# A change to a kernel

A Trainium2 kernel in Tile for eight cores. Each change is traced through the code before it is run; then its result is given, and at the end why.

## The inputs

From the reference program:

~~~python
kernel_name = 'mk_prb_d1_jaxref_r4_b4c94a'
~~~

The reference program's inputs, by name, type and shape, before any split over the cores:

~~~text
L0_attn_x: bfloat16 [4, 2048, 256]
L0_attn_Wq: bfloat16 [256, 256]
L0_attn_bq: bfloat16 [256]
L0_attn_Wk: bfloat16 [256, 256]
L0_attn_bk: bfloat16 [256]
L0_attn_Wv: bfloat16 [256, 256]
L0_attn_bv: bfloat16 [256]
L0_attn_Wp: bfloat16 [256, 256]
L0_attn_bp: bfloat16 [256]
L0_attn_bias_table: bfloat16 [499, 16]
L0_attn_temperature: bfloat16 [1]
L0_ffn_w1: bfloat16 [1024, 256]
L0_ffn_b1: bfloat16 [1024]
L0_ffn_w2: bfloat16 [256, 1024]
L0_ffn_b2: bfloat16 [256]
~~~

## The kernel

This version passes the check below.

~~~python
import numpy as np
import concourse.bass as bass
import concourse.tile as tile
from concourse import mybir
FP = mybir.dt.float32
BF = mybir.dt.bfloat16
ALU = mybir.AluOpType
ACTF = mybir.ActivationFunctionType
AX = mybir.AxisListType
ET = mybir.EngineType
NTOK = 2048
EMB = 256
NH = 16
NHG = 4
NT = 16
WLEN = 768
SLOTS = 3
def input_shard_spec():
    return {"L0_attn_x": (("core_a", "core_b"), None, None)}
def kernel(tc, ins, outs):
    nc = tc.nc
    out = outs[0]
    pid = nc.partition_id()
    half = pid % 2
    ident_np = np.eye(128, dtype=np.float32)
    ident_d = nc.inline_tensor(ident_np, name="ident_c")
    flip_d = nc.inline_tensor(np.ascontiguousarray(ident_np[::-1]), name="flip_c")
    scr = nc.dram_tensor("bias_scr", [NH, WLEN], BF)
    scr2 = nc.dram_tensor("bias_scr2", [NH, 512], BF)
    from contextlib import ExitStack
    with ExitStack() as st:
        con = st.enter_context(tc.sbuf_pool(name="con", bufs=1))
        wk = st.enter_context(tc.sbuf_pool(name="wk", bufs=2))
        pp = st.enter_context(tc.sbuf_pool(name="pp", bufs=4))
        w1p = st.enter_context(tc.sbuf_pool(name="w1p", bufs=1))
        dr = st.enter_context(tc.tile_pool(name="dr", bufs=1, space=bass.MemoryType.DRAM))
        ps_s = st.enter_context(tc.psum_pool(name="ps_s", bufs=2))
        ps_a = st.enter_context(tc.psum_pool(name="ps_a", bufs=1))
        ps_m = st.enter_context(tc.psum_pool(name="ps_m", bufs=1))
        st.enter_context(tc.manual_schedule(engines={ET.Activation}))
        nc.scalar.preload_act_table_set("natural_log_exp_and_others")
        xo = con.tile([128, NT, EMB], BF, name="xo")
        xv = ins["L0_attn_x"][0].rearrange("(i two p) c -> two p i c", two=2, p=128)
        own = xv[bass.ds(half, 1)].rearrange("o p i c -> (o p) i c")
        oth = xv[bass.ds(1 - half, 1)].rearrange("o p i c -> (o p) i c")
        nc.sync.dma_start(out=xo[:, 0:2], in_=own[:, 0:2])
        nc.sync.dma_start(out=xo[:, 2:4], in_=own[:, 2:4])
        wraw = {}
        def load_w(nm):
            t = con.tile([128, 2, EMB], BF, name="raw" + nm)
            nc.scalar.dma_start(out=t[:], in_=ins["L0_attn_" + nm].rearrange("(k p) c -> p k c", p=128))
            wraw[nm] = t
        load_w("Wk")
        load_w("Wq")
        identf = con.tile([128, 128], FP, name="identf")
        nc.scalar.dma_start(out=identf[:], in_=ident_d[:, :])
        brow = con.tile([1, 3, NH, 32], BF, name="brow")
        nc.vector.memset(brow[:], 0.0)
        nc.vector.memset(brow[:, 1, :, 16:17], 1.0)
        tmp1 = con.tile([128, 1], BF, name="tmp1")
        nc.scalar.dma_start(out=tmp1[:], in_=ins["L0_attn_temperature"][:].partition_broadcast(128))
        with nc.allow_non_contiguous_dma(reason="padded bias rows"):
            for k, nm in enumerate(("bq", "bk", "bv")):
                nc.scalar.dma_start(out=brow[:, k, :, 0:16], in_=ins["L0_attn_" + nm].rearrange("(o h d) -> o h d", o=1, d=16))
        nc.sync.dma_start(out=xo[:, 4:8], in_=own[:, 4:8])
        load_w("Wv")
        nc.sync.dma_start(out=xo[:, 8:12], in_=oth[:, 0:4])
        nc.sync.dma_start(out=xo[:, 12:16], in_=oth[:, 4:8])
        wpad = {}
        for nm in ("Wk", "Wq"):
            t = con.tile([128, 2, NH, 32], BF, name="pad" + nm)
            nc.gpsimd.memset(t[:], 0.0)
            wpad[nm] = t
        ident = con.tile([128, 128], BF, name="ident")
        nc.vector.tensor_copy(ident[:], identf[:])
        epsb = con.tile([128, 1], FP, name="epsb")
        nc.vector.memset(epsb[:], 1e-5)
        one1 = con.tile([1, 1], BF, name="one1")
        nc.vector.memset(one1[:], 1.0)
        vt = con.tile([128, NT, NH, 32], BF, name="vt")
        for c in range(4):
            nc.gpsimd.memset(vt[:, 4 * c:4 * c + 4, :, 16:32], 1.0)
        flipf = con.tile([128, 128], FP, name="flipf")
        flip = con.tile([128, 128], BF, name="flip")
        tab = con.tile([128, 4, NH], BF, name="tab")
        nc.gpsimd.memset(tab[:], 0.0)
        wp_pad = con.tile([128, NHG, EMB], BF, name="wp_pad")
        nc.gpsimd.memset(wp_pad[:], 0.0)
        w1n = con.tile([128, 8, EMB], BF, name="w1n")
        w2n = con.tile([128, 2, 1024], BF, name="w2n")
        bpb = con.tile([128, EMB], BF, name="bpb")
        b2b = con.tile([128, EMB], BF, name="b2b")
        b1b = con.tile([128, 8], BF, name="b1b")
        def late_loads():
            nc.sync.dma_start(out=flipf[:], in_=flip_d[:, :])
            tv = ins["L0_attn_bias_table"]
            nc.sync.dma_start(out=tab[:, 0:3, :], in_=tv[0:384, :].rearrange("(k p) h -> p k h", p=128))
            nc.sync.dma_start(out=tab[0:115, 3, :], in_=tv[384:499, :])
            nc.vector.tensor_copy(flip[:], flipf[:])
        def later_loads():
            nc.sync.dma_start(out=w1n[:], in_=ins["L0_ffn_w1"].rearrange("(t p) c -> p t c", p=128))
            nc.sync.dma_start(out=w2n[:], in_=ins["L0_ffn_w2"].rearrange("(t p) c -> p t c", p=128))
            wpv = ins["L0_attn_Wp"].rearrange("(g j d) c -> j d g c", j=4, d=16)
            for j in range(4):
                nc.sync.dma_start(out=wp_pad[32 * j:32 * j + 16, :, :], in_=wpv[j])
            nc.sync.dma_start(out=bpb[:], in_=ins["L0_attn_bp"][:].partition_broadcast(128))
            nc.sync.dma_start(out=b2b[:], in_=ins["L0_ffn_b2"][:].partition_broadcast(128))
            with nc.allow_non_contiguous_dma(reason="tiny"):
                nc.sync.dma_start(out=b1b[:], in_=ins["L0_ffn_b1"].rearrange("(t p) -> p t", p=128))
        late_loads()
        sc = con.tile([128, 1], FP, name="sc")
        bqk = con.tile([128, 3, NHG], FP, name="bqk")
        bv_b = con.tile([128, NHG], BF, name="bv_b")
        def small_consts():
            nc.vector.tensor_scalar(sc[:], tmp1[:], 0.1, 10.0, op0=ALU.max, op1=ALU.min)
            nc.vector.reciprocal(sc[:], sc[:])
            nc.vector.tensor_scalar_mul(sc[:], sc[:], 1.0 / 16.0)
            for nm in ("Wk", "Wq"):
                nc.scalar.copy(wpad[nm][:, :, :, 0:16], wraw[nm][:].rearrange("p k (h d) -> p k h d", d=16))
            pbias = ps_m.tile([128, 3, NHG], FP, name="M")
            for k in range(3):
                for g in range(NHG):
                    nc.tensor.matmul(pbias[:, k, g:g + 1], brow[:, k, 4 * g:4 * g + 4, :].rearrange("o h d -> o (h d)"), one1[:], start=True, stop=True)
            nc.vector.tensor_copy(bqk[:], pbias[:])
            nc.vector.tensor_copy(bv_b[:], pbias[:, 2, :])
        mv = con.tile([128, NT, 2], FP, name="mv")
        rstd = con.tile([128, NT], FP, name="rstd")
        xnT = con.tile([128, 2, NTOK], BF, name="xnT")
        kT = con.tile([128, NHG, NTOK], BF, name="kT")
        qT = con.tile([128, NHG, 1024], BF, name="qT")
        def ln_stats(c):
            for i in range(4 * c, 4 * c + 4):
                bs = wk.tile([128, 6], FP, name="bs")
                nc.vector.bn_stats(bs[:], xo[:, i, :])
                nc.vector.bn_aggr(mv[:, i, :], bs[:])
            s = slice(4 * c, 4 * c + 4)
            nc.scalar.activation(rstd[:, s], mv[:, s, 1], ACTF.Ln, bias=epsb[:])
            nc.scalar.activation(rstd[:, s], rstd[:, s], ACTF.Exp, scale=-0.5)
        def ln_apply(c):
            xn = wk.tile([128, 4, EMB], BF, name="xn")
            for i in range(4 * c, 4 * c + 4):
                eng = nc.vector if c == 0 else nc.gpsimd
                eng.tensor_scalar(xn[:, i - 4 * c, :], xo[:, i, :], mv[:, i, 0:1], rstd[:, i:i + 1], op0=ALU.subtract, op1=ALU.mult)
            for k in range(2):
                pt = ps_m.tile([128, 512], BF, name="M")
                for ii in range(4):
                    nc.tensor.transpose(pt[:, 128 * ii:128 * ii + 128], xn[:, ii, 128 * k:128 * k + 128], ident[:])
                if c == 0 and k == 1:
                    nc.scalar.copy(xnT[:, k, 512 * c:512 * c + 512], pt[:])
                else:
                    nc.vector.tensor_copy(xnT[:, k, 512 * c:512 * c + 512], pt[:])
        def proj_k(c, g, pool=None):
            p = (pool or ps_m).tile([128, 512], FP, name="S" if pool is ps_s else "M")
            for k in range(2):
                nc.tensor.matmul(p[:], wpad["Wk"][:, k, 4 * g:4 * g + 4, :].rearrange("p h d -> p (h d)"), xnT[:, k, 512 * c:512 * c + 512], start=(k == 0), stop=(k == 1))
            nc.vector.tensor_scalar_add(kT[:, g, 512 * c:512 * c + 512], p[:], bqk[:, 1, g:g + 1])
        def proj_q(c, g, pool=None):
            p = (pool or ps_m).tile([128, 512], FP, name="S" if pool is ps_s else "M")
            for k in range(2):
                nc.tensor.matmul(p[:], wpad["Wq"][:, k, 4 * g:4 * g + 4, :].rearrange("p h d -> p (h d)"), xnT[:, k, 512 * c:512 * c + 512], start=(k == 0), stop=(k == 1))
            nc.vector.tensor_scalar(qT[:, g, 512 * c:512 * c + 512], p[:], bqk[:, 0, g:g + 1], sc[:], op0=ALU.add, op1=ALU.mult)
        def proj_v(i):
            p = ps_m.tile([128, EMB], FP, name="M")
            for k in range(2):
                nc.tensor.matmul(p[:], xnT[:, k, 128 * i:128 * i + 128], wraw["Wv"][:, k, :], start=(k == 0), stop=(k == 1))
            nc.vector.tensor_copy(vt[:, i, :, 0:16], p[:].rearrange("p (h d) -> p h d", d=16))
        def chunk_rest(c):
            proj_k(c, 0)
            if c == 0:
                proj_q(0, 0)
            for i in range(4 * c, 4 * c + 4):
                proj_v(i)
        ln_stats(0)
        small_consts()
        ln_apply(0)
        proj_k(0, 0, ps_s)
        proj_q(0, 0, ps_s)
        ln_stats(1)
        ln_stats(2)
        for i in range(4):
            proj_v(i)
        biasT = con.tile([128, 4, NH, 128], BF, name="biasT")
        wext = con.tile([NH, WLEN], FP, name="wext")
        whl = con.tile([NH, WLEN], BF, name="whl")
        t498 = con.tile([NH, 1], FP, name="t498")
        def bias_prep():
            pb = ps_m.tile([NH, 512], BF, name="M")
            for k in range(4):
                nc.tensor.transpose(pb[:, 128 * k:128 * k + 128], tab[:, k, :], ident[:])
            nc.gpsimd.memset(wext[:], 0.0)
            nc.vector.tensor_copy(t498[:], pb[:, 498:499])
            nc.vector.tensor_scalar(wext[:, 0:499], pb[:, 0:499], t498[:], sc[0:NH, :], op0=ALU.subtract, op1=ALU.mult)
            nc.vector.tensor_copy(whl[:], wext[:])
            nc.sync.dma_start(out=scr[:, :], in_=whl[:])
            nc.sync.dma_start(out=scr2[:, :], in_=whl[:, bass.ds(half * 256, 512)])
            sa, sb = scr[:, :], scr2[:, :]
            for blk in range(4):
                if blk < 2:
                    src = bass.AP(sa.tensor, 128 * (1 + 2 * blk), [[1, 128], [WLEN, NH], [1, 128]])
                else:
                    src = bass.AP(sb.tensor, 256 * (blk - 2), [[1, 128], [512, NH], [1, 128]])
                nc.sync.dma_start(out=biasT[:, blk], in_=src)
        KORD = [0, 1, 2, 3, 4, 5, 8, 9, 10, 11, 12, 13, 6, 7, 14, 15]
        BIAS = {(6, 0): 1, (7, 0): 0, (7, 1): 1, (14, 0): 3, (15, 0): 2, (15, 1): 3}
        alpha1 = con.tile([128, 8], FP, name="alpha1")
        b1 = con.tile([128, 8], FP, name="b1")
        w1T = con.tile([128, 2, 1024], BF, name="w1T")
        w2T = con.tile([128, 8, EMB], BF, name="w2T")
        al2 = con.tile([128, EMB], FP, name="al2")
        hT = con.tile([128, 8, 1024], BF, name="hT")
        base = con.tile([128, 8, EMB], FP, name="base")
        cb = con.tile([128, EMB], FP, name="cb")
        def ffn_prep():
            nc.vector.tensor_copy(b1[:], b1b[:])
            nc.vector.tensor_reduce(alpha1[:], w1n[:], axis=AX.X, op=ALU.add, apply_absolute_value=True)
            nc.vector.tensor_scalar_mul(alpha1[:], alpha1[:], 1.0 / EMB)
            sg = w1p.tile([128, 8, EMB], BF, name="sg")
            sl = w1p.tile([128, 8, EMB], BF, name="sl")
            nc.vector.tensor_scalar(sg[:], w1n[:], 0.0, None, op0=ALU.is_gt)
            nc.vector.tensor_scalar(sl[:], w1n[:], 0.0, None, op0=ALU.is_lt)
            nc.vector.tensor_sub(sg[:], sg[:], sl[:])
            for k in range(2):
                for q in range(2):
                    pt = ps_m.tile([128, 512], BF, name="M")
                    for t in range(4):
                        nc.tensor.transpose(pt[:, 128 * t:128 * t + 128], sg[:, 4 * q + t, 128 * k:128 * k + 128], ident[:])
                    nc.vector.tensor_copy(w1T[:, k, 512 * q:512 * q + 512], pt[:])
            w2r = w1p.tile([128, 8, EMB], BF, name="w2r")
            for q in range(4):
                pt = ps_m.tile([128, 2, EMB], BF, name="M")
                for t in range(2):
                    for d in range(2):
                        nc.tensor.transpose(pt[:, t, 128 * d:128 * d + 128], w2n[:, d, 128 * (2 * q + t):128 * (2 * q + t) + 128], ident[:])
                nc.vector.tensor_copy(w2r[:, 2 * q:2 * q + 2, :], pt[:])
            sg2 = w1p.tile([128, 8, EMB], BF, name="sg")
            sl2 = w1p.tile([128, 8, EMB], BF, name="sl")
            nc.vector.tensor_scalar(sg2[:], w2r[:], 0.0, None, op0=ALU.is_gt)
            nc.vector.tensor_scalar(sl2[:], w2r[:], 0.0, None, op0=ALU.is_lt)
            nc.vector.tensor_sub(w2T[:], sg2[:], sl2[:])
            ab = w1p.tile([128, 8, EMB], BF, name="sg")
            nc.vector.tensor_mul(ab[:], w2T[:], w2r[:])
            ones = con.tile([128, 128], BF, name="ones")
            nc.vector.memset(ones[:], 1.0 / 1024.0)
            pa = ps_m.tile([128, EMB], FP, name="M")
            for t in range(8):
                nc.tensor.matmul(pa[:], ones[:], ab[:, t, :], start=(t == 0), stop=(t == 7))
            nc.vector.tensor_copy(al2[:], pa[:])
            bvr = con.tile([128, NHG, 128], BF, name="bvr")
            nc.vector.tensor_copy(bvr[:], bv_b[:].unsqueeze(2).to_broadcast([128, NHG, 128]))
            pc = ps_m.tile([128, EMB], FP, name="M")
            for g in range(NHG):
                nc.tensor.matmul(pc[:], bvr[:, g, :], wp_pad[:, g, :], start=(g == 0), stop=(g == NHG - 1))
            nc.vector.tensor_add(cb[:], pc[:], bpb[:])
            nc.vector.tensor_add(cb[:], cb[:], b2b[:])
        def ffn_up():
            for t in range(8):
                p = ps_s.tile([128, 2, 512], FP, name="S")
                for c in range(2):
                    for k in range(2):
                        nc.tensor.matmul(p[:, c, :], w1T[:, k, 128 * t:128 * t + 128], xnT[:, k, 512 * c:512 * c + 512], start=(k == 0), stop=(k == 1))
                nc.scalar.activation(hT[:, t, :].rearrange("p (c f) -> p c f", c=2), p[:], ACTF.Gelu, bias=b1[:, t:t + 1], scale=alpha1[:, t:t + 1])
        def ffn_down():
            for i in range(8):
                p = ps_m.tile([128, EMB], FP, name="M")
                for t in range(8):
                    nc.tensor.matmul(p[:], hT[:, t, 128 * i:128 * i + 128], w2T[:, t, :], start=(t == 0), stop=(t == 7))
                xb = wk.tile([128, EMB], FP, name="xb")
                nc.gpsimd.tensor_tensor(xb[:], xo[:, i, :], cb[:], op=ALU.add)
                nc.vector.tensor_mul(base[:, i, :], p[:], al2[:])
                nc.gpsimd.tensor_tensor(base[:, i, :], base[:, i, :], xb[:], op=ALU.add)
        QB = [(0, 512), (512, 256), (768, 128), (896, 128)]
        attT = con.tile([128, NHG, 1024], BF, name="attT")
        ob = con.tile([128, 8, EMB], BF, name="ob")
        mask = [16 + (i % 16) for i in range(32)]
        units = []
        for bi, (q0, qw) in enumerate(QB):
            m = 512 // qw
            for g in range(NHG):
                for kg in range(NT // m):
                    for j in range(4):
                        units.append((bi, g, kg, j))
        state = {}
        def finish_head_group(bi, g):
            q0, qw = QB[bi]
            acc = state.pop((bi, g))
            accs = wk.tile([128, 512], FP, name="accs")
            nc.vector.tensor_copy(accs[:, 0:qw], acc[:, 0:qw])
            den = wk.tile([128, 512], FP, name="den")
            nc.vector.stream_shuffle(den[:, 0:qw], accs[:, 0:qw], mask)
            nc.vector.reciprocal(den[:, 0:qw], den[:, 0:qw])
            nc.vector.tensor_mul(attT[:, g, q0:q0 + qw], accs[:, 0:qw], den[:, 0:qw])
        def finish_block(bi):
            q0, qw = QB[bi]
            i0, n = q0 // 128, qw // 128
            for i in range(i0, i0 + n):
                p = ps_m.tile([128, EMB], FP, name="M")
                for g in range(NHG):
                    nc.tensor.matmul(p[:], attT[:, g, 128 * i:128 * i + 128], wp_pad[:, g, :], start=(g == 0), stop=(g == NHG - 1))
                nc.vector.tensor_add(ob[:, i, :], p[:], base[:, i, :])
            mine = ob[:, i0:i0 + n, :].rearrange("p i c -> p (i c)")
            every = dr.tile([128, 8, n * EMB], BF, name="every%d" % bi)
            with tc.collective(replica_groups=[list(range(8))], shared_outs=[every[:]], sems=1) as cc:
                (recv,) = cc.sems
                inc = cc.remote_dma_broadcast_einops(every[:], mine, remote_sem=recv, repeat="R p f -> S p R f")
                cc.wait_inc(recv, inc, acquire=[every[:]])
            ov = out.rearrange("b (i two p) c -> p b two i c", two=2, p=128)
            ev = every[:].rearrange("p (b two) (i c) -> p b two i c", two=2, c=EMB)
            for b in range(4):
                for t in range(2):
                    nc.sync.dma_start(out=ov[:, b, t, i0:i0 + n, :], in_=ev[:, b, t])
        def attn_tile(tu):
            S = ps_s.tile([128, SLOTS, 512], FP, name="S")
            P = pp.tile([128, SLOTS, 512], BF, name="P")
            n = len(tu)
            for z in range(4):
                for s, (bi, g, kg, j) in enumerate(tu):
                    q0, qw = QB[bi]
                    m = 512 // qw
                    if z >= m:
                        continue
                    r = slice(32 * j, 32 * j + 32)
                    kt = KORD[kg * m + z]
                    nc.tensor.matmul(S[:, s, z * qw:(z + 1) * qw], kT[r, g, 128 * kt:128 * kt + 128], qT[r, g, q0:q0 + qw], start=True, stop=True, tile_position=(32 * j, 0))
            for s, (bi, g, kg, j) in enumerate(tu):
                q0, qw = QB[bi]
                m = 512 // qw
                for z in range(m):
                    kt = KORD[kg * m + z]
                    for il in range(2):
                        if (kt, il) in BIAS and q0 <= 128 * il < q0 + qw:
                            a = z * qw + 128 * il - q0
                            nc.tensor.matmul(S[:, s, a:a + 128], flip[:], biasT[:, BIAS[(kt, il)], 4 * g + j, :], start=False, stop=True, skip_group_check=True)
            nc.scalar.activation(P[:, 0:n, :], S[:, 0:n, :], ACTF.Exp)
            for s, (bi, g, kg, j) in enumerate(tu):
                q0, qw = QB[bi]
                m = 512 // qw
                if (bi, g) not in state:
                    state[(bi, g)] = ps_a.tile([128, 512], FP, name="acc")
                acc = state[(bi, g)]
                for z in range(m):
                    kt = KORD[kg * m + z]
                    nc.tensor.matmul(acc[32 * j:32 * j + 32, 0:qw], vt[:, kt, 4 * g + j, :], P[:, s, z * qw:(z + 1) * qw], start=(kg * m + z == 0), stop=(kg * m + z == NT - 1), tile_position=(0, 32 * j))
                if kg == NT // m - 1 and j == 3:
                    finish_head_group(bi, g)
                    if g == NHG - 1:
                        finish_block(bi)
        tiles = [units[i:i + SLOTS] for i in range(0, len(units), SLOTS)]
        for ti, tu in enumerate(tiles):
            if ti == 0:
                ln_apply(1)
                chunk_rest(1)
                bias_prep()
                later_loads()
                ln_apply(2)
            if ti == 4:
                ln_stats(3)
                chunk_rest(2)
            if ti == 8:
                ln_apply(3)
                chunk_rest(3)
            if ti == 16:
                for g in range(1, NHG):
                    for c in range(4):
                        proj_k(c, g)
                    proj_q(0, g)
                for g in range(NHG):
                    proj_q(1, g)
                ffn_prep()
            if ti == 43:
                ffn_up()
                ffn_down()
            attn_tile(tu)
~~~

## The check

Each version is built for the chip and then run in the instruction-level simulator with its race detector on. The run must end, and the outputs must be finite and agree with the reference within bounds. A version can fail by a data race, a semaphore race, a deadlock, NaN or inf, wrong values, a read of memory that it has not written, or a refusal by the build. The simulator fills memory that was never written with NaN and refuses most reads of bytes that still belong to an earlier tile. Tile gives a tile its slot at its first write; tiles of one tag take their slots in the order in which the code first writes them, while other ready work may be reordered; a deadlock over slots is found when the kernel is built.

## Change 1, to the kernel above

~~~diff
--- before.py
+++ after.py
@@ -2,6 +2,7 @@
 import concourse.bass as bass
 import concourse.tile as tile
 from concourse import mybir
+from contextlib import ExitStack
 FP = mybir.dt.float32
 BF = mybir.dt.bfloat16
 ALU = mybir.AluOpType
@@ -15,6 +16,10 @@
 NT = 16
 WLEN = 768
 SLOTS = 3
+QB = [(0, 512), (512, 256), (768, 128), (896, 128)]
+KORD = [0, 1, 2, 3, 4, 5, 8, 9, 10, 11, 12, 13, 6, 7, 14, 15]
+BIAS = {(6, 0): 1, (7, 0): 0, (7, 1): 1, (14, 0): 3, (15, 0): 2, (15, 1): 3}
+GELU_AT = 41
 def input_shard_spec():
     return {"L0_attn_x": (("core_a", "core_b"), None, None)}
 def kernel(tc, ins, outs):
@@ -27,7 +32,6 @@
     flip_d = nc.inline_tensor(np.ascontiguousarray(ident_np[::-1]), name="flip_c")
     scr = nc.dram_tensor("bias_scr", [NH, WLEN], BF)
     scr2 = nc.dram_tensor("bias_scr2", [NH, 512], BF)
-    from contextlib import ExitStack
     with ExitStack() as st:
         con = st.enter_context(tc.sbuf_pool(name="con", bufs=1))
         wk = st.enter_context(tc.sbuf_pool(name="wk", bufs=2))
@@ -37,7 +41,7 @@
         ps_s = st.enter_context(tc.psum_pool(name="ps_s", bufs=2))
         ps_a = st.enter_context(tc.psum_pool(name="ps_a", bufs=1))
         ps_m = st.enter_context(tc.psum_pool(name="ps_m", bufs=1))
-        st.enter_context(tc.manual_schedule(engines={ET.Activation}))
+        st.enter_context(tc.manual_schedule(engines={ET.Activation, ET.PE, ET.DVE, ET.Pool}))
         nc.scalar.preload_act_table_set("natural_log_exp_and_others")
         xo = con.tile([128, NT, EMB], BF, name="xo")
         xv = ins["L0_attn_x"][0].rearrange("(i two p) c -> two p i c", two=2, p=128)
@@ -46,57 +50,59 @@
         nc.sync.dma_start(out=xo[:, 0:2], in_=own[:, 0:2])
         nc.sync.dma_start(out=xo[:, 2:4], in_=own[:, 2:4])
         wraw = {}
-        def load_w(nm):
+        def load_w(nm, eng):
             t = con.tile([128, 2, EMB], BF, name="raw" + nm)
-            nc.scalar.dma_start(out=t[:], in_=ins["L0_attn_" + nm].rearrange("(k p) c -> p k c", p=128))
+            eng.dma_start(out=t[:], in_=ins["L0_attn_" + nm].rearrange("(k p) c -> p k c", p=128))
             wraw[nm] = t
-        load_w("Wk")
-        load_w("Wq")
+        load_w("Wk", nc.scalar)
+        load_w("Wq", nc.scalar)
         identf = con.tile([128, 128], FP, name="identf")
         nc.scalar.dma_start(out=identf[:], in_=ident_d[:, :])
         brow = con.tile([1, 3, NH, 32], BF, name="brow")
-        nc.vector.memset(brow[:], 0.0)
-        nc.vector.memset(brow[:, 1, :, 16:17], 1.0)
+        nc.gpsimd.memset(brow[:], 0.0)
+        nc.gpsimd.memset(brow[:, 1, :, 16:17], 1.0)
         tmp1 = con.tile([128, 1], BF, name="tmp1")
-        nc.scalar.dma_start(out=tmp1[:], in_=ins["L0_attn_temperature"][:].partition_broadcast(128))
         with nc.allow_non_contiguous_dma(reason="padded bias rows"):
-            for k, nm in enumerate(("bq", "bk", "bv")):
-                nc.scalar.dma_start(out=brow[:, k, :, 0:16], in_=ins["L0_attn_" + nm].rearrange("(o h d) -> o h d", o=1, d=16))
-        nc.sync.dma_start(out=xo[:, 4:8], in_=own[:, 4:8])
-        load_w("Wv")
+            for k, nm in enumerate(("bq", "bk")):
+                nc.sync.dma_start(out=brow[:, k, :, 0:16], in_=ins["L0_attn_" + nm].rearrange("(o h d) -> o h d", o=1, d=16))
+            nc.sync.dma_start(out=tmp1[:], in_=ins["L0_attn_temperature"][:].partition_broadcast(128))
+            nc.sync.dma_start(out=xo[:, 4:8], in_=own[:, 4:8])
+            load_w("Wv", nc.sync)
+            nc.sync.dma_start(out=brow[:, 2, :, 0:16], in_=ins["L0_attn_bv"].rearrange("(o h d) -> o h d", o=1, d=16))
         nc.sync.dma_start(out=xo[:, 8:12], in_=oth[:, 0:4])
+        tab = con.tile([128, 4, NH], BF, name="tab")
+        nc.gpsimd.memset(tab[:], 0.0)
+        tv = ins["L0_attn_bias_table"]
+        nc.sync.dma_start(out=tab[:, 0:3, :], in_=tv[0:384, :].rearrange("(k p) h -> p k h", p=128))
+        nc.sync.dma_start(out=tab[0:115, 3, :], in_=tv[384:499, :])
         nc.sync.dma_start(out=xo[:, 12:16], in_=oth[:, 4:8])
+        flipf = con.tile([128, 128], FP, name="flipf")
+        nc.sync.dma_start(out=flipf[:], in_=flip_d[:, :])
         wpad = {}
         for nm in ("Wk", "Wq"):
             t = con.tile([128, 2, NH, 32], BF, name="pad" + nm)
             nc.gpsimd.memset(t[:], 0.0)
             wpad[nm] = t
-        ident = con.tile([128, 128], BF, name="ident")
-        nc.vector.tensor_copy(ident[:], identf[:])
         epsb = con.tile([128, 1], FP, name="epsb")
         nc.vector.memset(epsb[:], 1e-5)
         one1 = con.tile([1, 1], BF, name="one1")
         nc.vector.memset(one1[:], 1.0)
+        ones = con.tile([128, 128], BF, name="ones")
+        nc.vector.memset(ones[:], 1.0 / 1024.0)
         vt = con.tile([128, NT, NH, 32], BF, name="vt")
-        for c in range(4):
-            nc.gpsimd.memset(vt[:, 4 * c:4 * c + 4, :, 16:32], 1.0)
-        flipf = con.tile([128, 128], FP, name="flipf")
+        nc.gpsimd.memset(vt[:, 0:4, :, 16:32], 1.0)
         flip = con.tile([128, 128], BF, name="flip")
-        tab = con.tile([128, 4, NH], BF, name="tab")
-        nc.gpsimd.memset(tab[:], 0.0)
+        ident = con.tile([128, 128], BF, name="ident")
         wp_pad = con.tile([128, NHG, EMB], BF, name="wp_pad")
-        nc.gpsimd.memset(wp_pad[:], 0.0)
         w1n = con.tile([128, 8, EMB], BF, name="w1n")
         w2n = con.tile([128, 2, 1024], BF, name="w2n")
         bpb = con.tile([128, EMB], BF, name="bpb")
         b2b = con.tile([128, EMB], BF, name="b2b")
         b1b = con.tile([128, 8], BF, name="b1b")
-        def late_loads():
-            nc.sync.dma_start(out=flipf[:], in_=flip_d[:, :])
-            tv = ins["L0_attn_bias_table"]
-            nc.sync.dma_start(out=tab[:, 0:3, :], in_=tv[0:384, :].rearrange("(k p) h -> p k h", p=128))
-            nc.sync.dma_start(out=tab[0:115, 3, :], in_=tv[384:499, :])
-            nc.vector.tensor_copy(flip[:], flipf[:])
+        sc = con.tile([128, 1], FP, name="sc")
+        bqk = con.tile([128, 3, NHG], FP, name="bqk")
+        bqs = con.tile([128, NHG], FP, name="bqs")
+        bv_b = con.tile([128, NHG], BF, name="bv_b")
         def later_loads():
             nc.sync.dma_start(out=w1n[:], in_=ins["L0_ffn_w1"].rearrange("(t p) c -> p t c", p=128))
             nc.sync.dma_start(out=w2n[:], in_=ins["L0_ffn_w2"].rearrange("(t p) c -> p t c", p=128))
@@ -107,90 +113,65 @@
             nc.sync.dma_start(out=b2b[:], in_=ins["L0_ffn_b2"][:].partition_broadcast(128))
             with nc.allow_non_contiguous_dma(reason="tiny"):
                 nc.sync.dma_start(out=b1b[:], in_=ins["L0_ffn_b1"].rearrange("(t p) -> p t", p=128))
-        late_loads()
-        sc = con.tile([128, 1], FP, name="sc")
-        bqk = con.tile([128, 3, NHG], FP, name="bqk")
-        bv_b = con.tile([128, NHG], BF, name="bv_b")
-        def small_consts():
-            nc.vector.tensor_scalar(sc[:], tmp1[:], 0.1, 10.0, op0=ALU.max, op1=ALU.min)
-            nc.vector.reciprocal(sc[:], sc[:])
-            nc.vector.tensor_scalar_mul(sc[:], sc[:], 1.0 / 16.0)
-            for nm in ("Wk", "Wq"):
-                nc.scalar.copy(wpad[nm][:, :, :, 0:16], wraw[nm][:].rearrange("p k (h d) -> p k h d", d=16))
-            pbias = ps_m.tile([128, 3, NHG], FP, name="M")
-            for k in range(3):
-                for g in range(NHG):
-                    nc.tensor.matmul(pbias[:, k, g:g + 1], brow[:, k, 4 * g:4 * g + 4, :].rearrange("o h d -> o (h d)"), one1[:], start=True, stop=True)
-            nc.vector.tensor_copy(bqk[:], pbias[:])
-            nc.vector.tensor_copy(bv_b[:], pbias[:, 2, :])
         mv = con.tile([128, NT, 2], FP, name="mv")
         rstd = con.tile([128, NT], FP, name="rstd")
         xnT = con.tile([128, 2, NTOK], BF, name="xnT")
         kT = con.tile([128, NHG, NTOK], BF, name="kT")
         qT = con.tile([128, NHG, 1024], BF, name="qT")
-        def ln_stats(c):
-            for i in range(4 * c, 4 * c + 4):
-                bs = wk.tile([128, 6], FP, name="bs")
-                nc.vector.bn_stats(bs[:], xo[:, i, :])
-                nc.vector.bn_aggr(mv[:, i, :], bs[:])
+        xns = {}
+        def st_tile(i):
+            bs = wk.tile([128, 6], FP, name="bs")
+            nc.vector.bn_stats(bs[:], xo[:, i, :])
+            nc.vector.bn_aggr(mv[:, i, :], bs[:])
+        def ln_rstd(c):
             s = slice(4 * c, 4 * c + 4)
             nc.scalar.activation(rstd[:, s], mv[:, s, 1], ACTF.Ln, bias=epsb[:])
             nc.scalar.activation(rstd[:, s], rstd[:, s], ACTF.Exp, scale=-0.5)
         def ln_apply(c):
-            xn = wk.tile([128, 4, EMB], BF, name="xn")
-            for i in range(4 * c, 4 * c + 4):
-                eng = nc.vector if c == 0 else nc.gpsimd
-                eng.tensor_scalar(xn[:, i - 4 * c, :], xo[:, i, :], mv[:, i, 0:1], rstd[:, i:i + 1], op0=ALU.subtract, op1=ALU.mult)
+            xns[c] = wk.tile([128, 4, EMB], BF, name="xn")
+            for z in range(4):
+                i = 4 * c + z
+                eng = nc.vector if (c == 0 and z != 3) else nc.gpsimd
+                eng.tensor_scalar(xns[c][:, z, :], xo[:, i, :], mv[:, i, 0:1], rstd[:, i:i + 1], op0=ALU.subtract, op1=ALU.mult)
+        def transp(c, pool, nm, split=False):
+            pt = pool.tile([128, 2, 512], BF, name=nm)
             for k in range(2):
-                pt = ps_m.tile([128, 512], BF, name="M")
-                for ii in range(4):
-                    nc.tensor.transpose(pt[:, 128 * ii:128 * ii + 128], xn[:, ii, 128 * k:128 * k + 128], ident[:])
-                if c == 0 and k == 1:
-                    nc.scalar.copy(xnT[:, k, 512 * c:512 * c + 512], pt[:])
-                else:
-                    nc.vector.tensor_copy(xnT[:, k, 512 * c:512 * c + 512], pt[:])
-        def proj_k(c, g, pool=None):
-            p = (pool or ps_m).tile([128, 512], FP, name="S" if pool is ps_s else "M")
+                for z in range(4):
+                    nc.tensor.transpose(pt[:, k, 128 * z:128 * z + 128], xns[c][:, z, 128 * k:128 * k + 128], ident[:])
+            cs = slice(512 * c, 512 * c + 512)
+            if split:
+                nc.vector.tensor_copy(xnT[:, 0, cs], pt[:, 0, :])
+                nc.scalar.copy(xnT[:, 1, cs], pt[:, 1, :])
+            else:
+                nc.vector.tensor_copy(xnT[:, :, cs], pt[:])
+        def proj_mm(p, nm, c, g):
             for k in range(2):
-                nc.tensor.matmul(p[:], wpad["Wk"][:, k, 4 * g:4 * g + 4, :].rearrange("p h d -> p (h d)"), xnT[:, k, 512 * c:512 * c + 512], start=(k == 0), stop=(k == 1))
+                nc.tensor.matmul(p, wpad[nm][:, k, 4 * g:4 * g + 4, :].rearrange("p h d -> p (h d)"), xnT[:, k, 512 * c:512 * c + 512], start=(k == 0), stop=(k == 1))
+        def proj_k(c, g):
+            p = ps_m.tile([128, 512], FP, name="M")
+            proj_mm(p[:], "Wk", c, g)
             nc.vector.tensor_scalar_add(kT[:, g, 512 * c:512 * c + 512], p[:], bqk[:, 1, g:g + 1])
-        def proj_q(c, g, pool=None):
-            p = (pool or ps_m).tile([128, 512], FP, name="S" if pool is ps_s else "M")
-            for k in range(2):
-                nc.tensor.matmul(p[:], wpad["Wq"][:, k, 4 * g:4 * g + 4, :].rearrange("p h d -> p (h d)"), xnT[:, k, 512 * c:512 * c + 512], start=(k == 0), stop=(k == 1))
+        def proj_q(c, g):
+            p = ps_m.tile([128, 512], FP, name="M")
+            proj_mm(p[:], "Wq", c, g)
             nc.vector.tensor_scalar(qT[:, g, 512 * c:512 * c + 512], p[:], bqk[:, 0, g:g + 1], sc[:], op0=ALU.add, op1=ALU.mult)
         def proj_v(i):
-            p = ps_m.tile([128, EMB], FP, name="M")
-            for k in range(2):
-                nc.tensor.matmul(p[:], xnT[:, k, 128 * i:128 * i + 128], wraw["Wv"][:, k, :], start=(k == 0), stop=(k == 1))
-            nc.vector.tensor_copy(vt[:, i, :, 0:16], p[:].rearrange("p (h d) -> p h d", d=16))
-        def chunk_rest(c):
-            proj_k(c, 0)
-            if c == 0:
-                proj_q(0, 0)
-            for i in range(4 * c, 4 * c + 4):
-                proj_v(i)
-        ln_stats(0)
-        small_consts()
-        ln_apply(0)
-        proj_k(0, 0, ps_s)
-        proj_q(0, 0, ps_s)
-        ln_stats(1)
-        ln_stats(2)
-        for i in range(4):
-            proj_v(i)
+            p = ps_m.tile([128, 2, EMB], FP, name="M")
+            for z in range(2):
+                for k in range(2):
+                    nc.tensor.matmul(p[:, z, :], xnT[:, k, 128 * (i + z):128 * (i + z) + 128], wraw["Wv"][:, k, :], start=(k == 0), stop=(k == 1))
+            nc.vector.tensor_copy(vt[:, i:i + 2, :, 0:16], p[:].rearrange("p z (h d) -> p z h d", d=16))
         biasT = con.tile([128, 4, NH, 128], BF, name="biasT")
         wext = con.tile([NH, WLEN], FP, name="wext")
         whl = con.tile([NH, WLEN], BF, name="whl")
         t498 = con.tile([NH, 1], FP, name="t498")
         def bias_prep():
+            nc.vector.tensor_copy(flip[:], flipf[:])
             pb = ps_m.tile([NH, 512], BF, name="M")
             for k in range(4):
                 nc.tensor.transpose(pb[:, 128 * k:128 * k + 128], tab[:, k, :], ident[:])
-            nc.gpsimd.memset(wext[:], 0.0)
             nc.vector.tensor_copy(t498[:], pb[:, 498:499])
-            nc.vector.tensor_scalar(wext[:, 0:499], pb[:, 0:499], t498[:], sc[0:NH, :], op0=ALU.subtract, op1=ALU.mult)
-            nc.vector.tensor_copy(whl[:], wext[:])
+            nc.vector.tensor_scalar(whl[:, 0:499], pb[:, 0:499], t498[:], sc[0:NH, :], op0=ALU.subtract, op1=ALU.mult)
             nc.sync.dma_start(out=scr[:, :], in_=whl[:])
             nc.sync.dma_start(out=scr2[:, :], in_=whl[:, bass.ds(half * 256, 512)])
             sa, sb = scr[:, :], scr2[:, :]
@@ -200,8 +181,6 @@
                 else:
                     src = bass.AP(sb.tensor, 256 * (blk - 2), [[1, 128], [512, NH], [1, 128]])
                 nc.sync.dma_start(out=biasT[:, blk], in_=src)
-        KORD = [0, 1, 2, 3, 4, 5, 8, 9, 10, 11, 12, 13, 6, 7, 14, 15]
-        BIAS = {(6, 0): 1, (7, 0): 0, (7, 1): 1, (14, 0): 3, (15, 0): 2, (15, 1): 3}
         alpha1 = con.tile([128, 8], FP, name="alpha1")
         b1 = con.tile([128, 8], FP, name="b1")
         w1T = con.tile([128, 2, 1024], BF, name="w1T")
@@ -210,65 +189,63 @@
         hT = con.tile([128, 8, 1024], BF, name="hT")
         base = con.tile([128, 8, EMB], FP, name="base")
         cb = con.tile([128, EMB], FP, name="cb")
-        def ffn_prep():
-            nc.vector.tensor_copy(b1[:], b1b[:])
-            nc.vector.tensor_reduce(alpha1[:], w1n[:], axis=AX.X, op=ALU.add, apply_absolute_value=True)
-            nc.vector.tensor_scalar_mul(alpha1[:], alpha1[:], 1.0 / EMB)
-            sg = w1p.tile([128, 8, EMB], BF, name="sg")
-            sl = w1p.tile([128, 8, EMB], BF, name="sl")
-            nc.vector.tensor_scalar(sg[:], w1n[:], 0.0, None, op0=ALU.is_gt)
-            nc.vector.tensor_scalar(sl[:], w1n[:], 0.0, None, op0=ALU.is_lt)
-            nc.vector.tensor_sub(sg[:], sg[:], sl[:])
+        sg = w1p.tile([128, 8, EMB], BF, name="sg")
+        sl = w1p.tile([128, 8, EMB], BF, name="sl")
+        w2r = w1p.tile([128, 8, EMB], BF, name="w2r")
+        bvr = con.tile([128, NHG, 128], BF, name="bvr")
+        def f_alpha(z):
+            s = slice(2 * z, 2 * z + 2)
+            nc.vector.tensor_reduce(alpha1[:, s], w1n[:, s, :], axis=AX.X, op=ALU.add, apply_absolute_value=True)
+            if z == 3:
+                nc.vector.tensor_scalar_mul(alpha1[:], alpha1[:], 1.0 / EMB)
+                nc.vector.tensor_copy(b1[:], b1b[:])
+        def f_sign(dst, src, z):
+            s = slice(4 * z, 4 * z + 4)
+            nc.vector.tensor_scalar(sg[:, s, :], src[:, s, :], 0.0, None, op0=ALU.is_gt)
+            nc.vector.tensor_scalar(sl[:, s, :], src[:, s, :], 0.0, None, op0=ALU.is_lt)
+            nc.vector.tensor_sub(dst[:, s, :], sg[:, s, :], sl[:, s, :])
+        def f_w1t(q):
+            pt = ps_m.tile([128, 2, 512], BF, name="M")
             for k in range(2):
-                for q in range(2):
-                    pt = ps_m.tile([128, 512], BF, name="M")
-                    for t in range(4):
-                        nc.tensor.transpose(pt[:, 128 * t:128 * t + 128], sg[:, 4 * q + t, 128 * k:128 * k + 128], ident[:])
-                    nc.vector.tensor_copy(w1T[:, k, 512 * q:512 * q + 512], pt[:])
-            w2r = w1p.tile([128, 8, EMB], BF, name="w2r")
-            for q in range(4):
-                pt = ps_m.tile([128, 2, EMB], BF, name="M")
-                for t in range(2):
-                    for d in range(2):
-                        nc.tensor.transpose(pt[:, t, 128 * d:128 * d + 128], w2n[:, d, 128 * (2 * q + t):128 * (2 * q + t) + 128], ident[:])
-                nc.vector.tensor_copy(w2r[:, 2 * q:2 * q + 2, :], pt[:])
-            sg2 = w1p.tile([128, 8, EMB], BF, name="sg")
-            sl2 = w1p.tile([128, 8, EMB], BF, name="sl")
-            nc.vector.tensor_scalar(sg2[:], w2r[:], 0.0, None, op0=ALU.is_gt)
-            nc.vector.tensor_scalar(sl2[:], w2r[:], 0.0, None, op0=ALU.is_lt)
-            nc.vector.tensor_sub(w2T[:], sg2[:], sl2[:])
-            ab = w1p.tile([128, 8, EMB], BF, name="sg")
-            nc.vector.tensor_mul(ab[:], w2T[:], w2r[:])
-            ones = con.tile([128, 128], BF, name="ones")
-            nc.vector.memset(ones[:], 1.0 / 1024.0)
+                for t in range(4):
+                    nc.tensor.transpose(pt[:, k, 128 * t:128 * t + 128], sg[:, 4 * q + t, 128 * k:128 * k + 128], ident[:])
+            nc.vector.tensor_copy(w1T[:, :, 512 * q:512 * q + 512], pt[:])
+        def f_w2t(q):
+            pt = ps_m.tile([128, 4, EMB], BF, name="M")
+            for t in range(4):
+                for d in range(2):
+                    nc.tensor.transpose(pt[:, t, 128 * d:128 * d + 128], w2n[:, d, 128 * (4 * q + t):128 * (4 * q + t) + 128], ident[:])
+            nc.vector.tensor_copy(w2r[:, 4 * q:4 * q + 4, :], pt[:])
+        def f_abs(z):
+            s = slice(4 * z, 4 * z + 4)
+            nc.vector.tensor_mul(sg[:, s, :], w2T[:, s, :], w2r[:, s, :])
+        def f_al2():
             pa = ps_m.tile([128, EMB], FP, name="M")
             for t in range(8):
-                nc.tensor.matmul(pa[:], ones[:], ab[:, t, :], start=(t == 0), stop=(t == 7))
+                nc.tensor.matmul(pa[:], ones[:], sg[:, t, :], start=(t == 0), stop=(t == 7))
             nc.vector.tensor_copy(al2[:], pa[:])
-            bvr = con.tile([128, NHG, 128], BF, name="bvr")
+        def f_cb():
             nc.vector.tensor_copy(bvr[:], bv_b[:].unsqueeze(2).to_broadcast([128, NHG, 128]))
             pc = ps_m.tile([128, EMB], FP, name="M")
             for g in range(NHG):
                 nc.tensor.matmul(pc[:], bvr[:, g, :], wp_pad[:, g, :], start=(g == 0), stop=(g == NHG - 1))
             nc.vector.tensor_add(cb[:], pc[:], bpb[:])
             nc.vector.tensor_add(cb[:], cb[:], b2b[:])
-        def ffn_up():
+            for i in range(8):
+                nc.gpsimd.tensor_tensor(base[:, i, :], xo[:, i, :], cb[:], op=ALU.add)
+        def f_up(t):
+            p = ps_s.tile([128, 2, 512], FP, name="S")
+            for c in range(2):
+                for k in range(2):
+                    nc.tensor.matmul(p[:, c, :], w1T[:, k, 128 * t:128 * t + 128], xnT[:, k, 512 * c:512 * c + 512], start=(k == 0), stop=(k == 1))
+            nc.scalar.activation(hT[:, t, :].rearrange("p (c f) -> p c f", c=2), p[:], ACTF.Gelu, bias=b1[:, t:t + 1], scale=alpha1[:, t:t + 1])
+        def f_down(i):
+            p = ps_m.tile([128, EMB], FP, name="M")
             for t in range(8):
-                p = ps_s.tile([128, 2, 512], FP, name="S")
-                for c in range(2):
-                    for k in range(2):
-                        nc.tensor.matmul(p[:, c, :], w1T[:, k, 128 * t:128 * t + 128], xnT[:, k, 512 * c:512 * c + 512], start=(k == 0), stop=(k == 1))
-                nc.scalar.activation(hT[:, t, :].rearrange("p (c f) -> p c f", c=2), p[:], ACTF.Gelu, bias=b1[:, t:t + 1], scale=alpha1[:, t:t + 1])
-        def ffn_down():
-            for i in range(8):
-                p = ps_m.tile([128, EMB], FP, name="M")
-                for t in range(8):
-                    nc.tensor.matmul(p[:], hT[:, t, 128 * i:128 * i + 128], w2T[:, t, :], start=(t == 0), stop=(t == 7))
-                xb = wk.tile([128, EMB], FP, name="xb")
-                nc.gpsimd.tensor_tensor(xb[:], xo[:, i, :], cb[:], op=ALU.add)
-                nc.vector.tensor_mul(base[:, i, :], p[:], al2[:])
-                nc.gpsimd.tensor_tensor(base[:, i, :], base[:, i, :], xb[:], op=ALU.add)
-        QB = [(0, 512), (512, 256), (768, 128), (896, 128)]
+                nc.tensor.matmul(p[:], hT[:, t, 128 * i:128 * i + 128], w2T[:, t, :], start=(t == 0), stop=(t == 7))
+            yb = wk.tile([128, EMB], FP, name="yb")
+            nc.vector.tensor_mul(yb[:], p[:], al2[:])
+            nc.vector.tensor_add(base[:, i, :], base[:, i, :], yb[:])
         attT = con.tile([128, NHG, 1024], BF, name="attT")
         ob = con.tile([128, 8, EMB], BF, name="ob")
         mask = [16 + (i % 16) for i in range(32)]
@@ -279,24 +256,22 @@
                 for kg in range(NT // m):
                     for j in range(4):
                         units.append((bi, g, kg, j))
+        tiles = [units[i:i + SLOTS] for i in range(0, len(units), SLOTS)]
         state = {}
-        def finish_head_group(bi, g):
+        fill = []
+        dfill = []
+        def norm_piece(bi, g, accs, den, a, w):
             q0, qw = QB[bi]
-            acc = state.pop((bi, g))
-            accs = wk.tile([128, 512], FP, name="accs")
-            nc.vector.tensor_copy(accs[:, 0:qw], acc[:, 0:qw])
-            den = wk.tile([128, 512], FP, name="den")
-            nc.vector.stream_shuffle(den[:, 0:qw], accs[:, 0:qw], mask)
-            nc.vector.reciprocal(den[:, 0:qw], den[:, 0:qw])
-            nc.vector.tensor_mul(attT[:, g, q0:q0 + qw], accs[:, 0:qw], den[:, 0:qw])
-        def finish_block(bi):
+            nc.vector.reciprocal(den[:, a:a + w], den[:, a:a + w])
+            nc.vector.tensor_mul(attT[:, g, q0 + a:q0 + a + w], accs[:, a:a + w], den[:, a:a + w])
+        def out_tile(i):
+            p = ps_m.tile([128, EMB], FP, name="M")
+            for g in range(NHG):
+                nc.tensor.matmul(p[:], attT[:, g, 128 * i:128 * i + 128], wp_pad[:, g, :], start=(g == 0), stop=(g == NHG - 1))
+            nc.vector.tensor_add(ob[:, i, :], p[:], base[:, i, :])
+        def send_block(bi):
             q0, qw = QB[bi]
             i0, n = q0 // 128, qw // 128
-            for i in range(i0, i0 + n):
-                p = ps_m.tile([128, EMB], FP, name="M")
-                for g in range(NHG):
-                    nc.tensor.matmul(p[:], attT[:, g, 128 * i:128 * i + 128], wp_pad[:, g, :], start=(g == 0), stop=(g == NHG - 1))
-                nc.vector.tensor_add(ob[:, i, :], p[:], base[:, i, :])
             mine = ob[:, i0:i0 + n, :].rearrange("p i c -> p (i c)")
             every = dr.tile([128, 8, n * EMB], BF, name="every%d" % bi)
             with tc.collective(replica_groups=[list(range(8))], shared_outs=[every[:]], sems=1) as cc:
@@ -308,10 +283,21 @@
             for b in range(4):
                 for t in range(2):
                     nc.sync.dma_start(out=ov[:, b, t, i0:i0 + n, :], in_=ev[:, b, t])
-        def attn_tile(tu):
+        def finish_head_group(bi, g):
+            q0, qw = QB[bi]
+            acc = state.pop((bi, g))
+            accs = wk.tile([128, 512], FP, name="accs")
+            nc.vector.tensor_copy(accs[:, 0:qw], acc[:, 0:qw])
+            den = wk.tile([128, 512], FP, name="den")
+            nc.vector.stream_shuffle(den[:, 0:qw], accs[:, 0:qw], mask)
+            for a in range(0, qw, 128):
+                dfill.append(lambda a=a: norm_piece(bi, g, accs, den, a, 128))
+            if g == NHG - 1:
+                for i in range(q0 // 128, (q0 + qw) // 128):
+                    dfill.append(lambda i=i: out_tile(i))
+                dfill.append(lambda: send_block(bi))
+        def emit_S(tu):
             S = ps_s.tile([128, SLOTS, 512], FP, name="S")
-            P = pp.tile([128, SLOTS, 512], BF, name="P")
-            n = len(tu)
             for z in range(4):
                 for s, (bi, g, kg, j) in enumerate(tu):
                     q0, qw = QB[bi]
@@ -330,43 +316,100 @@
                         if (kt, il) in BIAS and q0 <= 128 * il < q0 + qw:
                             a = z * qw + 128 * il - q0
                             nc.tensor.matmul(S[:, s, a:a + 128], flip[:], biasT[:, BIAS[(kt, il)], 4 * g + j, :], start=False, stop=True, skip_group_check=True)
+            return S
+        def emit_exp(tu, S):
+            P = pp.tile([128, SLOTS, 512], BF, name="P")
+            n = len(tu)
             nc.scalar.activation(P[:, 0:n, :], S[:, 0:n, :], ACTF.Exp)
-            for s, (bi, g, kg, j) in enumerate(tu):
-                q0, qw = QB[bi]
-                m = 512 // qw
-                if (bi, g) not in state:
-                    state[(bi, g)] = ps_a.tile([128, 512], FP, name="acc")
-                acc = state[(bi, g)]
-                for z in range(m):
-                    kt = KORD[kg * m + z]
-                    nc.tensor.matmul(acc[32 * j:32 * j + 32, 0:qw], vt[:, kt, 4 * g + j, :], P[:, s, z * qw:(z + 1) * qw], start=(kg * m + z == 0), stop=(kg * m + z == NT - 1), tile_position=(0, 32 * j))
-                if kg == NT // m - 1 and j == 3:
-                    finish_head_group(bi, g)
-                    if g == NHG - 1:
-                        finish_block(bi)
-        tiles = [units[i:i + SLOTS] for i in range(0, len(units), SLOTS)]
-        for ti, tu in enumerate(tiles):
-            if ti == 0:
-                ln_apply(1)
-                chunk_rest(1)
-                bias_prep()
-                later_loads()
-                ln_apply(2)
-            if ti == 4:
-                ln_stats(3)
-                chunk_rest(2)
-            if ti == 8:
-                ln_apply(3)
-                chunk_rest(3)
-            if ti == 16:
-                for g in range(1, NHG):
-                    for c in range(4):
-                        proj_k(c, g)
-                    proj_q(0, g)
-                for g in range(NHG):
-                    proj_q(1, g)
-                ffn_prep()
-            if ti == 43:
-                ffn_up()
-                ffn_down()
-            attn_tile(tu)
+            return P
+        def emit_AV(tu, P):
+            for z in range(4):
+                for s, (bi, g, kg, j) in enumerate(tu):
+                    q0, qw = QB[bi]
+                    m = 512 // qw
+                    if z >= m:
+                        continue
+                    if (bi, g) not in state:
+                        state[(bi, g)] = ps_a.tile([128, 512], FP, name="acc")
+                    acc = state[(bi, g)]
+                    n = kg * m + z
+                    nc.tensor.matmul(acc[32 * j:32 * j + 32, 0:qw], vt[:, KORD[n], 4 * g + j, :], P[:, s, z * qw:(z + 1) * qw], start=(n == 0), stop=(n == NT - 1), tile_position=(0, 32 * j))
+                    if n == NT - 1 and j == 3:
+                        finish_head_group(bi, g)
+        for i in range(4):
+            st_tile(i)
+        ln_rstd(0)
+        for nm in ("Wk", "Wq"):
+            nc.scalar.copy(wpad[nm][:, :, :, 0:16], wraw[nm][:].rearrange("p k (h d) -> p k h d", d=16))
+        nc.vector.tensor_copy(ident[:], identf[:])
+        st_tile(4)
+        ln_apply(0)
+        transp(0, ps_s, "S", split=True)
+        nc.vector.tensor_scalar(sc[:], tmp1[:], 0.1, 10.0, op0=ALU.max, op1=ALU.min)
+        nc.vector.reciprocal(sc[:], sc[:])
+        nc.vector.tensor_scalar_mul(sc[:], sc[:], 1.0 / 16.0)
+        pbias = ps_m.tile([128, 3, NHG], FP, name="M")
+        for k in range(3):
+            for g in range(NHG):
+                nc.tensor.matmul(pbias[:, k, g:g + 1], brow[:, k, 4 * g:4 * g + 4, :].rearrange("o h d -> o (h d)"), one1[:], start=True, stop=True)
+        nc.vector.tensor_copy(bqk[:], pbias[:])
+        nc.vector.tensor_copy(bv_b[:], pbias[:, 2, :])
+        nc.vector.tensor_scalar_mul(bqs[:], bqk[:, 0, :], sc[:])
+        pk = ps_s.tile([128, SLOTS, 512], FP, name="S")
+        proj_mm(pk[:, 0, :], "Wk", 0, 0)
+        proj_mm(pk[:, 1, :], "Wq", 0, 0)
+        for i in range(5, 8):
+            st_tile(i)
+        nc.vector.tensor_scalar_add(kT[:, 0, 0:512], pk[:, 0, :], bqk[:, 1, 0:1])
+        nc.scalar.activation(qT[:, 0, 0:512], pk[:, 1, :], ACTF.Identity, bias=bqs[:, 0:1], scale=sc[:])
+        ln_rstd(1)
+        ln_apply(1)
+        nc.gpsimd.memset(vt[:, 4:16, :, 16:32], 1.0)
+        nc.gpsimd.memset(wp_pad[:], 0.0)
+        nc.gpsimd.memset(whl[:], 0.0)
+        later_loads()
+        fill += [lambda: proj_v(0), lambda: proj_v(2), lambda: transp(1, ps_m, "M"), lambda: proj_k(1, 0),
+                 bias_prep, lambda: proj_v(4), lambda: proj_v(6)]
+        for c in (2, 3):
+            fill += [lambda c=c: transp(c, ps_m, "M"), lambda c=c: proj_k(c, 0), lambda c=c: proj_v(4 * c), lambda c=c: proj_v(4 * c + 2)]
+        def kq(g):
+            return [lambda c=c: proj_k(c, g) for c in range(4)] + [lambda: proj_q(0, g)]
+        fill += kq(1)
+        fill += [lambda: f_sign(sg, w1n, 0), lambda: f_sign(sg, w1n, 1), lambda: f_w1t(0), lambda: f_w1t(1)]
+        fill += [lambda z=z: f_alpha(z) for z in range(4)]
+        fill += [lambda: f_w2t(0), lambda: f_w2t(1), lambda: f_sign(w2T, w2r, 0), lambda: f_sign(w2T, w2r, 1),
+                 lambda: f_abs(0), lambda: f_abs(1), f_al2, f_cb]
+        fill2 = kq(2) + [lambda i=i: f_down(i) for i in range(8)] + kq(3) + [lambda g=g: proj_q(1, g) for g in range(4)]
+        prev = None
+        for t, tu in enumerate(tiles):
+            if t == GELU_AT:
+                while fill:
+                    fill.pop(0)()
+                for u in range(2):
+                    f_up(u)
+                emit_AV(*prev)
+                prev = None
+                for u in range(2, 8):
+                    f_up(u)
+                fill += fill2
+            S = emit_S(tu)
+            if prev is not None:
+                emit_AV(*prev)
+            if fill:
+                fill.pop(0)()
+            if t == 1:
+                for i in range(8, 12):
+                    st_tile(i)
+            if t == 4:
+                for i in range(12, 16):
+                    st_tile(i)
+            if t in (3, 6):
+                ln_rstd(2 + (t == 6))
+                ln_apply(2 + (t == 6))
+            if dfill and (len(fill) == 0 or t % 2):
+                dfill.pop(0)()
+            P = emit_exp(tu, S)
+            prev = (tu, P)
+        emit_AV(*prev)
+        while dfill:
+            dfill.pop(0)()
~~~

### Trace

1. The hunks in order.
- Module constants move out, and `GELU_AT = 41` is new.
- `manual_schedule` grows from `{ET.Activation}` to `{ET.Activation, ET.PE, ET.DVE, ET.Pool}`.
- Loads are re-queued between scalar and sync. `brow` memsets go to gpsimd, and `tab` and `flipf` load early.
- `bqs` is new. `ln_stats` splits into `st_tile` and `ln_rstd`; `transp` and `proj_mm` are split out, and `proj_v` handles two tiles in one "M" tile.
- `bias_prep` writes `whl[:, 0:499]` directly and `wext` loses its use.
- The FFN becomes pieces (`f_alpha`, `f_sign`, `f_w1t`, `f_w2t`, `f_abs`, `f_al2`, `f_cb`, `f_up`, `f_down`), and `sg`, `sl`, `w2r` are now each one tile that the preparation pieces share.
- `finish_head_group` queues `norm_piece`, `out_tile` and `send_block` in `dfill`.
- `attn_tile` splits into `emit_S`, `emit_exp` and `emit_AV`. `emit_AV` now has z outermost, with `ps_a` tag "acc", bufs=1.
- The main loop pops one `fill` item per trip, after `emit_S` and the previous tile's `emit_AV`.

2. Start-up operands. `whl` is zeroed on Pool before `bias_prep` writes 0:499, so columns 499:768 hold zeros. `brow` is zeroed before its loads, and Tile orders those overlapping writes. `qT[:, 0, 0:512]` becomes sc*p + bqs with bqs = sc*bq, equal to (p + bq)*sc. The Identity activation takes `[128,1]` scale and bias from SBUF and reads PSUM, as the Trainium skill's "ScalarE: Activation LUTs" page allows. The Pool operations named (`brow`, `xn`, `base`) touch only SBUF. This start-up arithmetic is sound.

3. PSUM. `ps_s` holds 2 slots of [128,3,512] fp32, 6 KiB each, making 6 banks. `ps_a` has 1 and `ps_m` 1, for a total of 8. `transp` and `f_w1t` use [128,2,512] bf16 = 2 KiB, and `f_w2t` [128,4,256] bf16 = 2 KiB. `proj_v` uses [128,2,256] fp32 = 2 KiB. All fit one bank. The first matmul of z=1 in `proj_v` clears the bits of the finished z=0 half but not its data, so nothing is lost there.

4. Fill timetable against the keys of group 0. Items are 0 `proj_v(0)`, 1 `proj_v(2)`, 2 `transp(1)`, 3 `proj_k(1,0)`, 4 `bias_prep`, 5 `proj_v(4)`, 6 `proj_v(6)`, 7 `transp(2)`, 8 `proj_k(2,0)`, 9 `proj_v(8)`. Trip t issues item t after `emit_S` of tile t. Tile t holds units 3t to 3t+2, and in block 0 each kg has four units. Chunk 1 is first needed by unit 16 (kg 4, kt 4) in tile 5, and item 3 precedes it. Chunk 2 is first needed at kg 6, where KORD[6] = 8: unit 24, tile 8. `emit_S` at t = 8 reads `kT[r, 0, 1024:1152]`, yet item 8, the only writer of those columns, is popped later in the same trip. Those bytes are unwritten at the read.

5. The same test for values. `emit_AV` of tile 8 runs at t = 9, before item 9, `proj_v(8)`, so `vt[:, 8, :, 0:16]` is also unwritten then. Chunk 3 is first needed at kg 10, unit 40, tile 13; `proj_k(3,0)` is item 12 and `proj_v(12)` item 13, with AV of tile 13 at t = 14. Chunk 3 closes.

6. Later groups. Group 1 begins at unit 64, tile 21; items 15 to 19 precede it. Items end at 35, so `fill2` starts at t = 41: `proj_k(0..3, 2)` at 41 to 44, `proj_q(0,2)` at 45. Group 2 begins at unit 128, in tile 42 (126, 127, 128). It reads `qT[0:32, 2, 0:512]` three trips before its writer. Group 3 starts at tile 64, with items at 54 to 58, and block 1 starts in tile 85 after items 59 to 62. Those two close.

7. Do slots form a cycle at build? The tag "acc" has one slot. In block 0, m = 1. Tile 21 holds units 63 (group 0, last), 64 and 65. At z = 0, s = 0, n = 15 and j = 3, so `finish_head_group` issues the copy before unit 64 creates the next `acc`. This boundary closes. Tile 85, units 255 to 257, closes likewise because unit 255 has m = 1.

8. Block 1 starts at unit 256 with m = 2, eight kg and 32 units per group. Boundaries are 288, 320 and 352. Unit 288 starts tile 96, so that one is aligned. Unit 320 lies in tile 106 with 318 and 319. Units 318 and 319 are (1, 1, 7, 2) and (1, 1, 7, 3), and 320 is (1, 2, 0, 0).

9. `emit_AV` for tile 106 has `for z in range(4)` outside. At z = 0 it writes n = 14 for units 318 and 319 into group 1's `acc`. Then s = 2 finds (1, 2) not in `state`, calls `ps_a.tile([128, 512], FP, name="acc")` and issues its first matmul. Only at z = 1 come the n = 15 matmuls of 318 and 319 into the old `acc`, and only then `finish_head_group(1, 1)` with `tensor_copy(accs..., acc...)`.

10. Does anything let the new first write go ahead? The slot is given at first write, and the old tile is released only after all its accessors, including the two later matmuls and the copy. The old code had z innermost, completing units 318 and 319 before unit 320 began. PE is now in the manually scheduled set, so the later matmuls cannot be moved ahead of the blocked one. The blocked matmul needs the release, and the release needs matmuls behind it on the same engine: a cycle. Blocks 2 and 3 with m = 4 (16 units per group) repeat it wherever a boundary falls inside a tile.

11. Remaining slots. `xn` with two slots is safe: `xns[2]` at t = 3 follows `transp(0)`, and `xns[3]` at t = 6 follows `transp(1)` at t = 2. For `accs` and `den`, pieces drain before a third group arrives, since about 9 queued items at tile 85 precede the next finish at t = 96. Two `f_up` tiles before `emit_AV(*prev)` use the S slots, whose exps are already issued.

12. Weighing. Two kinds of fault are certain: early reads of `kT`, `vt` and `qT`, visible only when the program runs, and a slot cycle on "acc" at tile 106, found while the kernel is built. The build comes before the simulator, so the forecast is a deadlock over the single "acc" slot. The unwritten read at tile 8 would be the failure if the build somehow got through.

Verdict before the run: it deadlocks (chance of passing: 2 in 100).

### Result

The version deadlocked.

~~~text
concourse.bass_interp.DeadlockException: Deadlock detected!
Tile acc_2032 (needed by I-2033, InstMatmult from kernel.py::336) is waiting for a slot of tag 'acc' (without tag= or offset=, a tile's tag is its name) of pool 'ps_a' (bufs=1); all of that tag's slots are held by acc_1877.
If the tiles on a line above must be live at the same time, raise bufs= for their tag or give some of them another tag.
Core 0, ins I-2034, InstMatmult from kernel.py::336 deadlocked waiting for instruction I-2033, InstMatmult from kernel.py::336 to start in instruction I-2034
Core 0, ins I-2035, InstMatmult from kernel.py::336 deadlocked waiting for instruction I-2034, InstMatmult from kernel.py::336 to start in instruction I-2035
Core 0, ins I-2037, InstTensorCopy from kernel.py::290 deadlocked waiting for instruction I-2034, InstMatmult from kernel.py::336 to complete in instruction I-2037
Core 0, ins I-2037, InstTensorCopy from kernel.py::290 deadlocked waiting for instruction I-2035, InstMatmult from kernel.py::336 to complete in instruction I-2037
Core 0, ins I-2039, InstStreamShuffle from kernel.py::292 deadlocked waiting for instruction I-2037, InstTensorCopy from kernel.py::290 to complete in instruction I-2039
Core 0, ins I-2041, InstReciprocal from kernel.py::265 deadlocked waiting for instruction I-2039, InstStreamShuffle from kernel.py::292 to complete in instruction I-2041
Core 0, ins I-2042, InstTensorTensor from kernel.py::266 deadlocked waiting for instruction I-2039, InstStreamShuffle from kernel.py::292 to complete in instruction I-2042
Core 0, ins I-2042, InstTensorTensor from kernel.py::266 deadlocked waiting fo
~~~

## Trying a fix

Steps 9 and 10: `acc_1877` is group (1, 1), I-2033 is unit 320's first matmul into `acc_2032`, I-2034 and I-2035 the two late ones, I-2037 the copy. The repair tried here finishes each group before the next, and cures the late fills of steps 4 to 6.

~~~diff
--- before.py
+++ after.py
@@ -324,9 +324,9 @@
             return P
         def emit_AV(tu, P):
-            for z in range(4):
+            for gk, z in [(k, z) for k in sorted({u[:2] for u in tu}) for z in range(4)]:
                 for s, (bi, g, kg, j) in enumerate(tu):
                     q0, qw = QB[bi]
                     m = 512 // qw
-                    if z >= m:
+                    if z >= m or (bi, g) != gk:
                         continue
                     if (bi, g) not in state:
@@ -370,15 +370,15 @@
         later_loads()
         fill += [lambda: proj_v(0), lambda: proj_v(2), lambda: transp(1, ps_m, "M"), lambda: proj_k(1, 0),
-                 bias_prep, lambda: proj_v(4), lambda: proj_v(6)]
+                 bias_prep, lambda: proj_v(4)]
         for c in (2, 3):
             fill += [lambda c=c: transp(c, ps_m, "M"), lambda c=c: proj_k(c, 0), lambda c=c: proj_v(4 * c), lambda c=c: proj_v(4 * c + 2)]
         def kq(g):
             return [lambda c=c: proj_k(c, g) for c in range(4)] + [lambda: proj_q(0, g)]
-        fill += kq(1)
+        fill += [lambda: proj_v(6)] + kq(1)
         fill += [lambda: f_sign(sg, w1n, 0), lambda: f_sign(sg, w1n, 1), lambda: f_w1t(0), lambda: f_w1t(1)]
         fill += [lambda z=z: f_alpha(z) for z in range(4)]
         fill += [lambda: f_w2t(0), lambda: f_w2t(1), lambda: f_sign(w2T, w2r, 0), lambda: f_sign(w2T, w2r, 1),
-                 lambda: f_abs(0), lambda: f_abs(1), f_al2, f_cb]
-        fill2 = kq(2) + [lambda i=i: f_down(i) for i in range(8)] + kq(3) + [lambda g=g: proj_q(1, g) for g in range(4)]
+                 lambda: f_abs(0), lambda: f_abs(1), f_al2, f_cb] + kq(2)
+        fill2 = [lambda i=i: f_down(i) for i in range(8)] + kq(3) + [lambda g=g: proj_q(1, g) for g in range(4)]
         prev = None
         for t, tu in enumerate(tiles):
~~~

Each group's matmuls and copy now precede the next `acc`. `proj_k(2, 0)` falls on trip 7 before tile 8, `proj_v(8)` on 8, and `proj_v(6)` on 14 before tile 16. `kq(2)` fills trips 36 to 40, ahead of tile 42; `kq(3)` ends at 53, before tile 64. `transp(2)` on trip 6 still follows `ln_apply(2)` on trip 3. The remaining risk is a hidden fault in the collectives under the wider manual schedule. Chance of passing: 84 in 100.

The patched version passed the check.

The run confirms that the patched version builds and passes; it was not run on a chip. The patch cures the fault for the check, by real reordering. It gives up only the interleaving of z across two groups within a straddling tile, and the change's fill order. The boundaries in blocks 2 and 3 use the same loop and are mended with it. The fill hunks were not tested alone, so their need rests on the count.

## Why change 1 failed

The deciding rule is Tile's slot rule, and the message shows the wait that follows from it: with bufs=1 a new `acc` can be first written only when the old one's accessors are done. `ET.PE` in `manual_schedule` keeps PE in code order, so nothing behind the blocked matmul can free the slot. The parent looped z inside each unit and so finished unit 319 before it started 320. The link to tile 106 is a count, since the message prints no unit.

On a chip. The build stops while the instructions are being ordered, so no program exists and nothing reaches a chip.

The trace in hindsight. The forecast was right. Steps 8 to 10 decided it, and the recount agrees: unit 320 is 256 + 2 × 32, and tile 106 holds 318 to 320.

The second fault of steps 4 to 6 also recounts, but the build stopped first, so the result does not settle it: no version with that fault alone was run. The patched version lacks it: `proj_k(2, 0)` is item 7, `proj_v(8)` item 8, and `kq(2)` moves into `fill` as items 36 to 40.

To carry over. When a loop is turned inside out over units sharing a one-slot accumulator tag, take each tile that straddles two accumulators and check that the old one's last matmul and its copy are issued before the new one's first write, above all when the engine's order is fixed.
